# A change to a kernel

A Trainium2 kernel in raw Bass. Each change is traced through the code before it is run; then its result is given, and at the end why.

## The inputs

From the reference program:

~~~python
kernel_name = 'mk_gnn_ffn_d2_gnn_r16_0528b3'
~~~

The reference program's inputs, by name, type and shape:

~~~text
x: float32 [3125, 256]
src: int32 [50000]
dst: int32 [50000]
edge_type_16: int32 [50000]
edge_weight1: float32 [50000, 1]
L0_gnn_weight: float32 [16, 256, 256]
L0_ffn_gate_w: float32 [256, 16]
L0_ffn_gate_b: float32 [16]
L0_ffn_w1: float32 [16, 256, 512]
L0_ffn_w2: float32 [16, 256, 512]
L0_ffn_w3: float32 [16, 512, 256]
L1_gnn_W1: float32 [256, 256]
L1_gnn_a_src1: float32 [8, 32]
L1_gnn_a_dst1: float32 [8, 32]
L1_gnn_b1: float32 [256]
L1_gnn_W2: float32 [256, 256]
L1_gnn_a_src2: float32 [8, 32]
L1_gnn_a_dst2: float32 [8, 32]
L1_gnn_b2: float32 [256]
L1_ffn_sW1: float32 [256, 256]
L1_ffn_sb1: float32 [256]
L1_ffn_sW2: float32 [256, 128]
L1_ffn_sb2: float32 [128]
L1_ffn_sW3: float32 [128, 256]
L1_ffn_sb3: float32 [256]
L1_ffn_eW1: float32 [4, 256, 128]
L1_ffn_eb1: float32 [4, 128]
L1_ffn_eW2: float32 [4, 128, 64]
L1_ffn_eb2: float32 [4, 64]
L1_ffn_eW3: float32 [4, 64, 256]
L1_ffn_eb3: float32 [4, 256]
L1_ffn_gW: float32 [256, 4]
L1_ffn_gb: float32 [4]
~~~

## The kernel

This version passes the check below. Parts that the changes do not touch are left out, as marked.

~~~python
from contextlib import ExitStack
from itertools import islice
import concourse.bass as bass
from concourse import mybir
F32 = mybir.dt.float32
BF16 = mybir.dt.bfloat16
F32R = mybir.dt.float32r
I32 = mybir.dt.int32
U32 = mybir.dt.uint32
ALU = mybir.AluOpType
ACT = mybir.ActivationFunctionType
AX = mybir.AxisListType.X
P = 128
N = 3125
NT = 25
NP = NT * P
E = 50000
EW = 2 * P
ET = 196
S = 224
NS = NT + 1
SU = ET + NT
D = 256
R = 16
BIG = 1.0e30
CH = 8
CC = 2 * CH
NG4 = 4
NCH = S // CH
# ... lines 30 to 33 left out
MT = (2 * NP + R * (P - 1)) // P
# ... lines 35 to 42 left out
        self.sem = sem
        self.n = 0
    def put(self, ins):
        ins.then_inc(self.sem, 1)
        self.n += 1
        return self.n
def weave(*chains):
    chains = list(chains)
    while chains:
        for g in list(chains):
            if next(g, chains) is chains:
                chains.remove(g)
def none():
    return iter(())
def build(nc, a, out):
    with ExitStack() as ctx:
        def sb(name, shape, dt=F32):
            return ctx.enter_context(nc.sbuf_tensor(name, shape, dt))
        def sem(name):
            return ctx.enter_context(nc.semaphore(name))
        def sems(name, n):
            return [sem(f"{name}{i}") for i in range(n)]
        def dram(name, shape, dt=F32):
            return nc.dram_tensor(name, shape, dt, kind="Internal").ap()
        vec, act, ten, pool, sync = nc.vector, nc.scalar, nc.tensor, nc.gpsimd, nc.sync
        PS = ctx.enter_context(nc.psum_tensor("banks", [P, 8, 512], F32))
        B = [PS[:, i, :] for i in range(8)]
        XG = dram("xg", [MT * P, D])
        YG = dram("yg", [MT * P, D])
        TR = dram("tr", [NP * R, D])
        HT = [dram(f"ht{i}", [NP, ROW]) for i in range(2)]
        names = ("src", "dst", "rel", "nrm")
# ... lines 75 to 80 stand in the diff
        ident = sb("ident", [P, P])
        iorow = sb("iorow", [P, P])
        iocol = sb("iocol", [P, 1])
        iorowb = sb("iorowb", [P, P], BF16)
        onec = sb("onec", [P, 1])
# ... lines 86 to 92 left out
        dlT = sb("dlT", [P, 512])
# ... lines 94 to 101 left out
        with nc.sbuf_tensor("parts", [P, PARTS], F32R) as parts:
            pass
        arena = sb("arena", [P, ARENA])
        top = [0]
        def take(n, dt=F32):
            v = arena[:, top[0]:top[0] + n]
            top[0] += n
            assert top[0] <= ARENA, top[0]
            return v if dt == F32 else v.bitcast(dt)
        dv, ac, pl = Own(sem("own_dve")), Own(sem("own_act")), Own(sem("own_pool"))
        bar = sem("bar")
        d_out = sem("d_out")
        def arrive(eng):
            eng.drain().then_inc(bar, 1)
# ... lines 116 to 121 stand in the diff
        MV = {LN0: 0, LN1: NT, LN2: 2 * NT, LN3: 3 * NT}
        def pool_const():
            n = pl.put(pool.memset(ident[:, :], 0.0))
            pool.wait_ge(pl.sem, n)
            pool.affine_select(out=ident[:, :], in_=ident[:, :], compare_op=ALU.not_equal, fill=1.0, base=0,
                               pattern=[[-1, P]], channel_multiplier=1).then_inc(k_id, 1)
            pool.iota(ioi[:, :], [[1, P]], base=0, channel_multiplier=0).then_inc(k_io, 1)
            pool.iota(ioc[:, :], [[0, 1]], base=0, channel_multiplier=1).then_inc(k_io, 1)
            pool.iota(ios[:, :], [[P, 4]], base=0, channel_multiplier=1).then_inc(k_io, 1)
        def dve_const():
            vec.memset(X[:, NT - 1:NS, :], 0.0).then_inc(k_ok, 1)
            vec.memset(epsc[:, :], 1e-5).then_inc(k_ok, 1)
            vec.memset(onec[:, :], 1.0).then_inc(k_ok, 1)
            vec.wait_ge(k_io, 3)
# ... lines 136 to 142 stand in the diff
                sync.dma_start(X[:, t0:t1, :], a["x"][t0 * P:t1 * P, :].rearrange("(t p) d -> p t d", p=P)).then_inc(d_x[g], 16)
            sync.wait_ge(k_ok, 1)
            sync.dma_start(X[0:N - (NT - 1) * P, NT - 1, :], a["x"][(NT - 1) * P:N, :]).then_inc(d_x[NGR - 1], 16)
        def dve_norm(L, before, keep=None):
# ... lines 147 to 177 left out
        def pe_norm(L, keep=None, then=None):
# ... lines 179 to 191 left out
        def act_norm(L, then=None):
            for g in range(NGR + 1):
                if g < NGR:
                    act.wait_ge(mv_ok, MV[L] + (g + 1) * GT)
                    act.activation(rstd[:, g * GT:(g + 1) * GT], mv[:, g * GT:(g + 1) * GT, 1], ACT.Sqrt,
                                   bias=epsc[:, 0:1]).then_inc(sq_ok, 1)
# ... lines 198 to 211 left out
        whi, wlo = (parts[:, i * n:(i + 1) * n].rearrange("p (k r d) -> p k r d", k=2, r=R) for i in range(2))
# ... lines 213 to 215 left out
        padi = take(2 * EW, dt=I32)
        padf = take(EW)
        onesw = take(448)
        ones0 = take(P)
        upper0 = take(P)
        flagf = take(2)
        flagi = take(1, dt=I32)
        base_sort = top[0]
        stage = take(2 * R * D).rearrange("p (b n) -> p b n", b=2)
        wraw = stage.rearrange("p b n -> p (b n)").rearrange("p (k r d) -> p k r d", k=2, r=R)
        base1 = top[0]
        RW, RL = 125, 400
        ahead = [take(RL, dt=I32)[0:RW] for _ in range(2)]
        worse = take(RL)[0:RW]
        top[0] = base1
        fi = take(2, dt=I32)
        ff = take(2)
# ... lines 233 to 237 left out
        df = take(2)
        d128 = take(2)
        drow = take(EW)
        diag = take(2 * P).rearrange("p (g c) -> p g c", g=2)
# ... lines 242 to 246 left out
        dlb = pair(256, BF16)
# ... lines 248 to 258 stand in the diff
        rest = E - full
        tr_rows = TR.rearrange("(n r) d -> n (r d)", r=R)
        def sp_weights():
# ... lines 262 to 266 left out
            sync.dma_start(ahead[0], a["dst"].rearrange("(p j) -> p j", j=RL)).then_inc(d_ch, 16)
            sync.dma_start(ahead[1][0:RW - 1, :], a["dst"][1:E - RL + 1].rearrange("(p j) -> p j", j=RL)).then_inc(d_ch, 16)
            sync.dma_start(ahead[1][RW - 1:RW, 0:RL - 1], a["dst"][E - RL + 1:E].rearrange("(p j) -> p j", p=1)).then_inc(d_ch, 16)
            sync.dma_start(ahead[1][RW - 1:RW, RL - 1:RL], a["dst"][E - 1:E].rearrange("(p j) -> p j", p=1)).then_inc(d_ch, 16)
        def act_weights():
            for g in range(4):
                q = slice(4 * g, 4 * g + 4)
# ... lines 274 to 285 stand in the diff
                vec.tensor_tensor(wlo[:, :, q, :], wraw[:, :, q, :], whi[:, :, q, :].bitcast(F32), ALU.subtract).then_inc(wl_ok, 1)
# ... lines 287 to 299 stand in the diff
                pad = {"src": padi[0:1, 0:EW - rest], "rel": padi[0:1, 0:EW - rest],
                       "dst": padi[0:1, EW:2 * EW - rest], "nrm": padf[0:1, 0:EW - rest]}[k]
# ... lines 302 to 308 stand in the diff
            for j in range(8):
                m, b = 8 * i + j, j % 6
                if i == 0:
# ... lines 312 to 318 stand in the diff
                    ten.wait_ge(ev_ok, m - 5)
# ... lines 320 to 325 left out
                mm.then_inc(tm_ok, 1)
        def act_rows(i):
            if i > 1:
# ... lines 329 to 335 stand in the diff
        def sp_rows(i):
# ... lines 337 to 340 left out
        def dve_rows(i):
# ... lines 342 to 344 left out
            if i > 1:
                vec.wait_ge(tm_ok, 8 * (i - 1))
            n = dv.put(vec.tensor_copy(xhi[c], xs))
            vec.wait_ge(dv.sem, n)
            vec.tensor_tensor(xlo[c], xs, xhi[c].bitcast(F32), ALU.subtract).then_inc(xl_ok, 1)
# ... lines 350 to 357 left out
        recv = {k: (H if k == "nrm" else H.bitcast(I32))[0:RW, 0:4 * RL].rearrange("p (j k) -> p j k", k=4) for k in names}
# ... lines 359 to 365 stand in the diff
            eng.load([reg], flagi[0:1, 0:1])
            with eng.If_ne(reg, 0):
                body()
        def pool_sort():
            for k in names:
                pool.dma_start(raw[k], inputs[k].rearrange("(p j) -> p j", j=RL)).then_inc(s_in, 16)
            pool.iota(Vi, [[1, VB]], base=0, channel_multiplier=0).then_inc(s_io, 1)
            pool.wait_ge(s_pos, 5)
            pool.wait_ge(d_cp, 192)
# ... lines 375 to 382 left out
                pool.dma_start(SE[k].rearrange("t c -> (t c)")[0:E].rearrange("(p j) -> p j", j=RL), raw[k]).then_inc(s_se, 16)
# ... lines 384 to 390 stand in the diff
                ten.matmul(B[7][:, 0:448], upper0, H[:, c:c + 448], start=True, stop=True).then_inc(s_mm, 1)
        def dve_sort():
# ... lines 393 to 423 left out
            for n, k in enumerate(names):
# ... lines 425 to 441 stand in the diff
                for n, (src, dst) in enumerate(tabs):
# ... lines 443 to 445 left out
                    if n > 1:
                        ten.wait_ge(tb_ok, n - 1)
                    for g in range(4):
                        mm = ten.transpose(B[b][:, g * P:(g + 1) * P], src[:, g // 2, g % 2 * P:(g % 2 + 1) * P], ident[:, :])
                    mm.then_inc(e_pe, 1)
        def dve_tables(i):
            def step(ins):
# ... lines 453 to 462 stand in the diff
                vec.wait_ge(d_rw, 32)
# ... lines 464 to 470 stand in the diff
                    step(vec.tensor_scalar(junk[:, 0:ET], B[6][:, 0:ET], thr[:, g:g + 1], None, ALU.is_lt, ALU.add,
                                           accum_out=cnt0[:, g:g + 1]))
# ... lines 473 to 480 stand in the diff
                step(vec.tensor_copy(drow[0:1, :], B[7][0:1, 0:EW]))
                for m in doff:
                    dv.put(vec.tensor_scalar(doff[m][:, :], drow[0:1, 0:S], float(m), None, ALU.mult))
                for k in names:
                    vec.memset(rows[k][:, 1, :], 0.0 if k == "nrm" else 0).then_inc(ti_ok, 1)
                vec.memset(ne[:, :, 0:1], 1.0).then_inc(q_ok, 1)
                vec.memset(ne[:, :, EW:EW + 1], 1.0).then_inc(q_ok, 1)
                vec.wait_ge(d_rw, 160)
                vec.scalar_tensor_tensor(i1, rows["src"], float(R), rows["rel"], ALU.mult, ALU.add).then_inc(q_ok, 1)
                vec.tensor_copy(sf, rows["src"]).then_inc(q_ok, 1)
                for g in range(2):
                    vec.tensor_scalar(dl[:, g, :], rows["dst"][:, g, :], d128[:, g:g + 1], None, ALU.subtract).then_inc(q_ok, 1)
                vec.wait_ge(q_ok, 6)
                vec.tensor_copy(dlb, dl).then_inc(q_ok, 1)
                vec.tensor_tensor(ne[:, :, 1:EW], dl[:, :, 1:EW], dl[:, :, 0:EW - 1], ALU.not_equal).then_inc(q_ok, 1)
                vec.wait_ge(q_ok, 8)
                vec.tensor_scalar(rr, ne[:, :, 0:EW], -BIG, None, ALU.mult).then_inc(q_ok, 1)
            elif i == 7:
                for n, (src, dst) in enumerate(tabs):
                    vec.wait_ge(e_pe, 6 + n)
                    vec.tensor_copy(dst[:, :].rearrange("p (g s a) -> p g a s", g=2, a=2),
                                    B[6 + n % 2].rearrange("p (g a s) -> p g a s", g=2, a=2)).then_inc(tb_ok, 1)
# ... lines 503 to 509 stand in the diff
            for k in names:
                for g in range(2):
                    m = P if g == 0 else S - P
                    pool.indirect_dma_start(rows[k][0:m, g, :], None, SE[k],
                                            bass.IndirectOffsetOnAxis(ap=ti[0:m, g:g + 1], axis=0)).then_inc(d_rw, 16)
        def sp_tables(i):
            if i == 7:
                sync.wait_ge(q_ok, 9)
                for src, dst in ((rr, RD), (dlb, DLD)):
                    sync.dma_start(dst[0:P, :], src[:, 0, :]).then_inc(d_dl, 16)
                    sync.dma_start(dst[P:S, :], src[0:S - P, 1, :]).then_inc(d_dl, 16)
# ... lines 521 to 537 left out
        class Offsets:
# ... lines 539 to 542 left out
            def at(self, s):
                return self.eng.snap(self.regs[(s // CH) % 2][s % CH], min_val=0, max_val=self.most)
        rv, rm, rt, rp = bank(vec, "rv"), bank(vec, "rm"), bank(vec, "rt"), bank(ten, "rp")
        top[0] = base0
# ... lines 547 to 556 stand in the diff
            pool.wait_ge(d_tr[0], 32 * 13)
            pool.wait_ge(d_tr[1], 32 * 12)
            for s in range(SU):
                n = s % NG
                if s >= NG:
                    pool.wait_ge(gm_ok, s - NG + 1)
# ... lines 563 to 566 left out
        def pe_gather():
            ten.wait_ge(ev_ok, 8 * NT)
            for s in range(SU):
                n = s % NG
                ten.wait_ge(d_g[n], 32 * (s // NG + 1))
                ten.wait_ge(oh_r, 2 * s + 2)
                if s >= NG:
                    ten.wait_ge(ga_ok, s - NG + 1)
                ten.matmul(B[n][:, 0:D], OHr[:, n, 0, :], Gr[:, n, 0, :], start=True, stop=False)
# ... lines 576 to 582 stand in the diff
                    n = s % NG
                    if s >= NG:
                        vec.wait_ge(gm_ok, s - NG + 1)
                    for h in range(2):
# ... lines 587 to 592 stand in the diff
                        xo.load(q)
                    if q:
                        vec.wait_ge(ga_ok, q)
                    o = xf[:, bass.ds(xo.at(q), D)]
# ... lines 597 to 608 stand in the diff
        bb2 = [take(D) for _ in range(2)]
# ... lines 610 to 622 left out
        B5 = take(D)
# ... lines 624 to 628 left out
        posi = take(2 * NT, dt=I32).rearrange("p (k t) -> p k t", k=2)
# ... lines 630 to 642 left out
        both, seen, place = by_tile(R), by_tile(R, t=NT + 1), by_tile(R)
# ... lines 644 to 647 left out
        posf = take(2 * NT).rearrange("p (k t) -> p k t", k=2)
        upper = take(P)
        ones = take(P)
# ... lines 651 to 655 left out
        sil = [take(512) for _ in range(2)]
        hid = [take(512) for _ in range(2)]
        yst = [take(D) for _ in range(2)]
# ... lines 659 to 666 stand in the diff
        def flat(v):
# ... lines 668 to 672 left out
        def dve_softmax(x, w, tmp, nth):
            n = x.shape[1]
            step(vec.tensor_reduce(tmp[:, :, 0], x, AX, ALU.max))
            vec.tensor_tensor(x, x, tmp[:, :, 0:1].to_broadcast([P, n, w]), ALU.subtract).then_inc(ex_in, 1)
            vec.wait_ge(ex_ok, nth)
# ... lines 678 to 710 left out
        def pe_rank(b, t0, t1):
            n = t1 - t0
            ten.wait_ge(ru_ok, 2)
            ten.wait_ge(both_ok, b + 1)
            ten.matmul(B[2 + b][:, 0:n * R], upper, flat(both[:, t0:t1, :]), start=True, stop=False)
            ten.wait_ge(seen_ok, t1)
            ten.matmul(B[2 + b][:, 0:n * R], ones, flat(seen[:, t0:t1, :]), start=False, stop=True).then_inc(rk_ok, 1)
        def dve_routing():
            vec.memset(ones, 1.0).then_inc(ru_ok, 1)
            vec.memset(seen[:, 0, :], 0.0).then_inc(seen_ok, 1)
            dve_norm(LN1, lambda g: None, keep=XN)
# ... lines 722 to 728 stand in the diff
                                   float(P), None, ALU.mult))
            step(vec.tensor_tensor(cm3, cnt.rearrange("p (r o) -> p r o", o=1).to_broadcast([P, R, NT]), cm3, ALU.is_gt))
            step(vec.tensor_reduce(nt_, cm3, AX, ALU.add))
            step(vec.tensor_tensor_scan(ts_, ones[:, 0:R], nt_, 0.0, ALU.mult, ALU.add))
            step(vec.tensor_tensor(ts_, ts_, nt_, ALU.subtract))
            step(vec.scalar_tensor_tensor(place, rows_of(ts_, NT), float(P), place, ALU.mult, ALU.add))
# ... lines 735 to 741 stand in the diff
            step(vec.tensor_reduce(ej[0:1, 0:MT], cj[0:1], AX, ALU.add))
            n = dv.put(vec.tensor_scalar(ej[0:1, 0:MT], ej[0:1, 0:MT], -1.0, None, ALU.add))
            vec.memset(eji[0:1, MT:], 0).then_inc(ej_ok, 1)
            vec.wait_ge(dv.sem, n)
            vec.tensor_copy(eji[0:1, 0:MT], ej[0:1, 0:MT]).then_inc(ej_ok, 1)
# ... lines 747 to 750 left out
            for layer in range(2):
                wx, avb = wx2[layer], avb2[layer]
                for k in range(2):
                    for n in range(2):
                        step(vec.tensor_tensor(wtmp, wx[:, k, 0:D], avb[:, n, :], ALU.mult))
                        vec.tensor_reduce(wx[:, k, D + 8 * n:D + 8 * n + 8], wtmp.rearrange("p (h c) -> p h c", h=8), AX,
# ... lines 757 to 763 stand in the diff
            act_exp(lg[:, HALF:NT, :], 2)
        def pe_routing():
            def logits(i):
# ... lines 767 to 773 left out
                mm.then_inc(lg_ok, 1)
            pe_norm(LN1, keep=XN, then=logits)
# ... lines 776 to 788 stand in the diff
                    pool.indirect_dma_start(XG, bass.IndirectOffsetOnAxis(ap=posi[:, k, i:i + 1], axis=0), XN[:, i, :],
                                            None).then_inc(d_sc, 16)
        def sp_routing():
# ... lines 792 to 794 left out
            sync.dma_start(gbb, a["L0_ffn_gate_b"].rearrange("(o r) -> o r", o=1).to_broadcast([P, R])).then_inc(d_gw, 16)
            for layer in range(2):
                W, asrc, adst, bias = (a[f"L1_gnn_{n}{layer + 1}"] for n in ("W", "a_src", "a_dst", "b"))
                sync.dma_start(wx2[layer][:, :, 0:D], W.rearrange("(k p) c -> p k c", p=P)).then_inc(d_gp, 16)
                sync.dma_start(bb2[layer], bias.rearrange("(o c) -> o c", o=1).to_broadcast([P, D])).then_inc(d_gp, 16)
# ... lines 800 to 813 left out
            once(sb2, a["L1_ffn_sb2"].rearrange("(p o) -> p o", o=1), allow_slow_non_contiguous=True)
# ... lines 815 to 821 stand in the diff
        wv = [a[n].rearrange("e (k p) h -> p e k h", p=P) for n in ("L0_ffn_w1", "L0_ffn_w2", "L0_ffn_w3")]
# ... lines 823 to 831 left out
        def sp_grouped(j):
            b = j % NW
            if j >= NW:
# ... lines 835 to 841 stand in the diff
# ... lines 842 to 868 left out
        def pe_down(j):
# ... lines 870 to 875 left out
            for n, (x, w, h) in enumerate(terms):
# ... lines 877 to 883 stand in the diff
# ... lines 884 to 978 left out
        OT = [xtf[:, (4 + i) * CC * P // 2:(5 + i) * CC * P // 2].bitcast(BF16) for i in range(2)]
        hst = G[3].rearrange("p s c -> p (s c)")[:, 0:4 * ROW].rearrange("p (b c) -> p b c", b=4)
        SB = take(CC * 13, dt=BF16).rearrange("p (s c) -> p s c", c=26)
        OHb = [take(CC * P // 2, dt=BF16).rearrange("p (s c) -> p s c", c=P) for _ in range(2)]
# ... lines 983 to 988 left out
# ... lines 989 to 1004 stand in the diff
            def go(i):
                b = i % 4
                if i == 0:
                    ten.wait_ge(wx_ok, 8)
# ... lines 1009 to 1032 left out
        def pool_gat(L):
            for b in range(4):
                pool.wait_ge(d_ht[b], 16 * (L + 1) * (7, 6, 6, 6)[b])
            for c in range(NCH):
                for j in range(2 * steps_of(c)):
                    if c >= NG4 and j % 4 == 0:
                        pool.wait_ge(pr_ok, SU * L + (c - NG4) * CH + j // 2 + 2)
                    q = c * CC + j
                    pool.indirect_dma_start(G[c % NG4][:, j, :], None, HT[L],
                                            bass.IndirectOffsetOnAxis(ap=srcT[:, q:q + 1], axis=0)).then_inc(d_gat[c % NG4], 16)
        def sp_gat(L):
            for c in range(NCH):
# ... lines 1045 to 1047 left out
                sync.dma_start(rep[b], RD[c * CH:(c + 1) * CH, :].rearrange("s (o c) -> s o c", o=1)
# ... lines 1049 to 1056 stand in the diff
                act.wait_ge(*rows_in(L, c))
                if c:
# ... lines 1059 to 1081 stand in the diff
                    scores(q)
                if 0 <= n < NCH:
                    if n:
                        act.wait_ge(f_in, L * (NCH - 1) + n)
                        act.activation(fc, fc, ACT.Exp).then_inc(f_ok, 1)
# ... lines 1087 to 1094 stand in the diff
                ten.wait_ge(as_ok, k + 1)
                if c:
                    ten.wait_ge(sm_ok, k)
                for n in range(2):
                    t = ten.transpose(B[7][0:8 * CH, n * P:(n + 1) * P], AS[:, n * 8 * CH:(n + 1) * 8 * CH], ident[:, :])
                t.then_inc(sct_ok, 1)
# ... lines 1101 to 1107 stand in the diff
                    t = TB[:, bass.ds(to_.at(c * CH + j // 2), 48)]
                    mm = ten.matmul(B[4 + j // 8][:, 48 * (j % 8):48 * (j % 8) + 48], OT[b][:, j * P:(j + 1) * P], t,
                                    start=True, stop=True)
                mm.then_inc(e_ok, 1)
            def maxima(c):
                b, k = c % 2, L * NCH + c
                ten.wait_ge(scan_ok, k + 1)
                for n in range(2):
# ... lines 1116 to 1122 stand in the diff
                for j in range(CC):
# ... lines 1124 to 1128 left out
                mm.then_inc(mx_ok, 1)
# ... lines 1130 to 1141 left out
            for i in range(-2, NCH):
                c, n, q = i, i + 1, i + 2
                c_on, n_on, q_on = (0 <= k < NCH for k in (c, n, q))
# ... lines 1145 to 1157 left out
            def put(go, ready):
                ins = go()
                ins.wait_op(dv.sem, ready, "sem-ge")
                return ins
# ... lines 1162 to 1173 left out
        def dve_gat(L):
# ... lines 1175 to 1202 left out
            def adds(c, j0, j1):
                for j in range(j0, min(j1, steps_of(c))):
                    t = SU * L + c * CH + j
                    if c or j:
                        vec.wait_ge(ad_ok, t)
                    if j == 0 and "rescaled" in state:
                        vec.wait_ge(dv.sem, state["rescaled"])
                    o = ACC[:, bass.ds(ao_.at(c * CH + j), MSG)]
                    ins = vec.tensor_tensor(o, o, B[j % 4][:, 0:MSG], ALU.add)
                    ins.wait_op(pr_ok, t + 1, "sem-ge")
                    ins.then_inc(ad_ok, 1)
# ... lines 1214 to 1220 stand in the diff
                la = laT[:, c * CC:(c + 1) * CC].rearrange("p (s o) -> p s o", o=1)
# ... lines 1222 to 1224 left out
                vec.tensor_tensor(SM.rearrange("p (s a) h -> p s a h", a=2),
                                  B[7][:, EW:EW + P].rearrange("p (a s h) -> p s a h", a=2, h=8),
                                  la.rearrange("p (s a) o -> p s a o", a=2).to_broadcast([P, CH, 2, 8]),
                                  ALU.mult).then_inc(sm_ok, 1)
# ... lines 1229 to 1239 stand in the diff
                vec.wait_ge(mx_ok, k + 1)
                v = dv.put(vec.tensor_scalar(vp, pm[:, :, 8], -1.0, BIG, ALU.add, ALU.mult))
# ... lines 1242 to 1288 left out
            def open_sums(c):
                ao_.load(c * CH)
                if c:
                    vec.wait_ge(f_ok, L * (NCH - 1) + c)
                    vec.wait_ge(ad_ok, SU * L + c * CH)
# ... lines 1294 to 1298 left out
            for _ in thirds(lambda t: TB3[:, :, 16 * t:16 * t + 8], heads_of(tad), heads_of(ft), dv.sem, first):
                pass
            dv.n += 1
            for i in range(-2, NCH):
                c, n, q = i, i + 1, i + 2
# ... lines 1304 to 1310 stand in the diff
                    open_sums(n)
# ... lines 1312 to 1314 left out
        def dve_heads(g, done):
            t0 = g * GT
            vec.tensor_tensor(O[g % 3].rearrange("p t (h c) -> p (t h) c", c=32), acc3[:, t0 * 8:(t0 + GT) * 8, 0:32],
                              ft[:, t0 * 8:(t0 + GT) * 8].rearrange("p (n o) -> p n o", o=1).to_broadcast([P, 8 * GT, 32]),
                              ALU.mult).then_inc(done, 1)
# ... lines 1320 to 1525 left out
        def _(eng):
# ... lines 1527 to 1531 left out
            sp_routing()
# ... lines 1533 to 1539 stand in the diff
            sp_gat(1)
            sp_outputs()
        @block.gpsimd
        def _(eng):
# ... lines 1544 to 1563 left out
            meet(pool, 5)
# ... lines 1565 to 1574 stand in the diff
            act_moe()
# ... lines 1576 to 1591 left out
            for tc in range(NTC + 1):
                if tc < NTC:
                    act_hidden(tc)
                if tc == 1:
# ... lines 1596 to 1602 stand in the diff
            arrive(ten)
# ... lines 1604 to 1630 left out
        def _(eng):
# ... lines 1632 to 1678 left out
~~~

## The check

Each version is built for the chip and then run in the instruction-level simulator with its race detector on. The run must end, and the outputs must be finite and agree with the reference within bounds. A version can fail by a data race, a semaphore race, a deadlock, NaN or inf, wrong values, a read of memory that it has not written, or a refusal by the build. The simulator fills memory that was never written with NaN and refuses most reads of bytes that still belong to an earlier tile.

## Change 1, to the kernel above

~~~diff
--- before.py
+++ after.py
@@ -75,6 +75,7 @@
         SE = {k: dram("se_" + k, [ET, EW], F32 if k == "nrm" else I32) for k in names}
         RD = dram("rd", [S, EW])
         DLD = dram("dld", [S, EW], BF16)
+        OHD, OTD = (dram(n, [NCH * P, CC * P], BF16) for n in ("ohd", "otd"))
         REC = dram("rec", [E, 4], I32)
         X = sb("X", [P, NS, D])
         XT = sb("XT", [P, 2, NP])
@@ -116,6 +117,8 @@
         def meet(eng, k):
             eng.wait_ge(bar, 4 * (k + 1))
         k_io, k_id, k_ok = sem("k_io"), sem("k_id"), sem("k_ok")
+        CONST, PADS, ONES, WORSE, FLAG, FIRSTS, DIAG, SHIFT, ZEROS = 6, 9, 11, 12, 13, 14, 16, 17, 18
+        IDENT, UPPER, LOW2 = 1, 2, 3
         d_x = sems("d_x", NGR)
         mv_ok, sq_ok, xn_ok, tp_ok, xt_ok = (sem(n) for n in ("mv_ok", "sq_ok", "xn_ok", "tp_ok", "xt_ok"))
         LN0, LN1, LN2, ELU, LN3 = (NT * k for k in range(5))
@@ -136,7 +139,7 @@
             vec.tensor_copy(iorow[:, :], ioi[:, :]).then_inc(k_ok, 1)
             vec.tensor_copy(iorowb[:, :], ioi[:, :]).then_inc(k_ok, 1)
             vec.tensor_copy(iocol[:, :], ioc[:, :]).then_inc(k_ok, 1)
-            vec.wait_ge(k_ok, 6)
+            vec.wait_ge(k_ok, CONST)
         def sp_x():
             for g in range(NGR):
                 t0, t1 = g * GT, min(g * GT + GT, NT - 1)
@@ -248,11 +251,10 @@
         ne, rr = pair(2 * (EW + 1)), pair(512)
         tabs = [(i1, idx1T), (sf, srcT), (rows["nrm"], nrmT), (dl, dlT), (ne[:, :, 1:EW + 1], laT)]
         d_w, d_tr = sems("d_w", 4), sems("d_tr", 2)
-        wh_ok, wl_ok, wp_ok = sem("wh_ok"), sem("wl_ok"), sem("wp_ok")
-        pad_ok, d_cp, d_ch, worse_ok, up_ok = (sem(n) for n in ("pad_ok", "d_cp", "d_ch", "worse_ok", "up_ok"))
+        wh_ok, wl_ok = sem("wh_ok"), sem("wl_ok")
+        d_cp, d_ch = sem("d_cp"), sem("d_ch")
         xl_ok, tm_ok, ev_ok = sem("xl_ok"), sem("tm_ok"), sem("ev_ok")
-        e_pe, e_dv, flag_ok, z_ok, ti_ok, d_rw, d_dl = (sem(n) for n in ("e_pe", "e_dv", "flag_ok", "z_ok", "ti_ok",
-                                                                             "d_rw", "d_dl"))
+        e_pe, ti_ok, d_rw, d_dl = (sem(n) for n in ("e_pe", "ti_ok", "d_rw", "d_dl"))
         tb_ok, q_ok = sem("tb_ok"), sem("q_ok")
         inputs = {"src": a["src"], "dst": a["dst"], "rel": a["edge_type_16"], "nrm": a["edge_weight1"].rearrange("e o -> (e o)")}
         full = (ET - 1) * EW
@@ -274,12 +276,12 @@
                 act.wait_ge(d_w[g], 32)
                 act.copy(whi[:, :, q, :], wraw[:, :, q, :]).then_inc(wh_ok, 1)
         def dve_pads():
-            vec.memset(padi[0:1, 0:EW], 0).then_inc(pad_ok, 1)
-            vec.memset(padi[0:1, EW:2 * EW], 1000000).then_inc(pad_ok, 1)
-            vec.memset(padf[0:1, :], 0.0).then_inc(pad_ok, 1)
+            vec.memset(padi[0:1, 0:EW], 0).then_inc(k_ok, 1)
+            vec.memset(padi[0:1, EW:2 * EW], 1000000).then_inc(k_ok, 1)
+            vec.memset(padf[0:1, :], 0.0).then_inc(k_ok, 1)
         def dve_weights():
-            vec.memset(onesw, 1.0).then_inc(e_dv, 1)
-            vec.memset(ones0, 1.0).then_inc(e_dv, 1)
+            vec.memset(onesw, 1.0).then_inc(k_ok, 1)
+            vec.memset(ones0, 1.0).then_inc(k_ok, 1)
             for g in (0, 1, 3):
                 q = slice(4 * g, 4 * g + 4)
                 vec.wait_ge(wh_ok, g + 1)
@@ -287,13 +289,13 @@
             vec.wait_ge(d_ch, 64)
             n = dv.put(vec.tensor_tensor(worse, ahead[0], ahead[1], ALU.is_gt))
             vec.wait_ge(dv.sem, n)
-            vec.tensor_reduce(flagf[0:RW, 0:1], worse, AX, ALU.max).then_inc(worse_ok, 1)
+            vec.tensor_reduce(flagf[0:RW, 0:1], worse, AX, ALU.max).then_inc(k_ok, 1)
         def pool_weights():
             n = pl.put(pool.memset(upper0, 1.0))
             pool.wait_ge(pl.sem, n)
             pool.affine_select(out=upper0, in_=upper0, compare_op=ALU.is_gt, fill=0.0, base=0, pattern=[[1, P]],
-                               channel_multiplier=-1).then_inc(up_ok, 1)
-            pool.wait_ge(pad_ok, 3)
+                               channel_multiplier=-1).then_inc(k_id, 1)
+            pool.wait_ge(k_ok, PADS)
             for k in names:
                 pool.dma_start(SE[k][0:ET - 1, :], inputs[k][0:full].rearrange("(t c) -> t c", c=EW)).then_inc(d_cp, 16)
                 pool.dma_start(SE[k][ET - 1:ET, 0:rest], inputs[k][full:E].rearrange("(t c) -> t c", t=1)).then_inc(d_cp, 16)
@@ -302,7 +304,7 @@
                 pool.dma_start(SE[k][ET - 1:ET, rest:EW], pad).then_inc(d_cp, 16)
             q = slice(8, 12)
             pool.wait_ge(wh_ok, 3)
-            pool.tensor_tensor(wlo[:, :, q, :], wraw[:, :, q, :], whi[:, :, q, :].bitcast(F32), ALU.subtract).then_inc(wp_ok, 1)
+            pool.tensor_tensor(wlo[:, :, q, :], wraw[:, :, q, :], whi[:, :, q, :].bitcast(F32), ALU.subtract).then_inc(k_id, 1)
         def pe_rows(i):
             c = i % 2
             ten.wait_ge(xl_ok, i + 1)
@@ -312,7 +314,7 @@
                     if j == 5:
                         ten.wait_ge(xt_ok, LN0 + NT)
                     if j == 4:
-                        ten.wait_ge(wp_ok, 1)
+                        ten.wait_ge(k_id, LOW2)
                     elif j % 2 == 0:
                         ten.wait_ge(wl_ok, (1, 2, 0, 3)[j // 2])
                 if j > 5:
@@ -329,7 +331,7 @@
                 act.wait_ge(d_tr[i % 2], 32 * (i // 2))
             if i == 0:
                 act.wait_ge(wl_ok, 3)
-                act.wait_ge(wp_ok, 1)
+                act.wait_ge(k_id, LOW2)
             for j in range(8):
                 act.wait_ge(tm_ok, 8 * i + j + 1)
                 act.copy(stage[:, i % 2, j * 512:(j + 1) * 512], B[j % 6][:, :]).then_inc(ev_ok, 1)
@@ -359,7 +361,7 @@
         s_in, s_rec, s_back, s_se, s_io, s_hi, s_mm, s_pos, s_raw, s_wd = (sem("sort_" + n) for n in (
             "in", "rec", "back", "se", "io", "hist", "mm", "pos", "raw", "used"))
         def unsorted(eng, body):
-            eng.wait_ge(flag_ok, 1)
+            eng.wait_ge(k_ok, FLAG)
             eng.wait_ge(d_tr[0], 64)
             eng.wait_ge(d_tr[1], 64)
             reg = eng.alloc_register("unsorted")
@@ -384,7 +386,7 @@
             pool.wait_ge(s_se, 64)
             pool.memset(flagf[:, 1:2], 0.0)
         def pe_sort():
-            ten.wait_ge(up_ok, 1)
+            ten.wait_ge(k_id, UPPER)
             for t, c in enumerate(range(0, VB, 448)):
                 ten.wait_ge(s_hi, RL) if t == 0 else ten.wait_ge(s_wd, t)
                 ten.matmul(B[6][:, 0:448], ones0, H[:, c:c + 448], start=True, stop=True)
@@ -425,17 +427,16 @@
                 vec.tensor_copy(raw[k], recv[k][:, :, n]).then_inc(s_raw, 1)
         def pe_tables(i):
             if i == 2:
-                ten.wait_ge(worse_ok, 1)
-                ten.wait_ge(e_dv, 2)
+                ten.wait_ge(k_ok, WORSE)
                 ten.matmul(B[7][0:1, 0:1], flagf[0:RW, 0:1], ones0[0:RW, 0:1], start=True, stop=True).then_inc(e_pe, 1)
             elif i == 3:
                 unsorted(ten, pe_sort)
             elif i == 4:
-                ten.wait_ge(e_dv, 4)
+                ten.wait_ge(k_ok, DIAG)
                 for g in range(2):
                     ten.matmul(B[6][:, g * P:(g + 1) * P], ones0, diag[:, g, :], start=True, stop=True).then_inc(e_pe, 1)
             elif i == 5:
-                ten.wait_ge(e_dv, 5)
+                ten.wait_ge(k_ok, SHIFT)
                 for g in range(2):
                     ten.matmul(B[7][0:1, g * P:(g + 1) * P], df[:, g:g + 1], ident[:, :], start=True, stop=True).then_inc(e_pe, 1)
             elif i == 7:
@@ -453,10 +454,10 @@
                 vec.wait_ge(dv.sem, dv.put(ins))
             if i == 2:
                 vec.wait_ge(e_pe, 1)
-                vec.tensor_copy(flagi[0:1, :], B[7][0:1, 0:1]).then_inc(flag_ok, 1)
+                vec.tensor_copy(flagi[0:1, :], B[7][0:1, 0:1]).then_inc(k_ok, 1)
             elif i == 3:
                 unsorted(vec, dve_sort)
-                vec.memset(fi, 1000000).then_inc(z_ok, 1)
+                vec.memset(fi, 1000000).then_inc(k_ok, 1)
                 n0 = dv.put(vec.tensor_copy(sio, ios[:, 0:2]))
                 vec.wait_ge(dv.sem, n0)
                 n1 = dv.put(vec.tensor_scalar(thr, sio, float(P), float(P), ALU.mult, ALU.add))
@@ -464,7 +465,7 @@
                 step(vec.tensor_copy(ff, fi))
                 step(vec.scalar_tensor_tensor(ff, sio, float(P), ff, ALU.mult, ALU.add))
                 for g in range(2):
-                    vec.tensor_scalar(diag[:, g, :], ident[:, :], ff[:, g:g + 1], None, ALU.mult).then_inc(e_dv, 1)
+                    vec.tensor_scalar(diag[:, g, :], ident[:, :], ff[:, g:g + 1], None, ALU.mult).then_inc(k_ok, 1)
             elif i == 4:
                 vec.wait_ge(e_pe, 3)
                 for g in range(2):
@@ -473,8 +474,8 @@
                 step(vec.tensor_scalar(tf, cnt0, -1.0, 0.0, ALU.add, ALU.max))
                 vec.tensor_copy(ti, tf).then_inc(ti_ok, 1)
                 step(vec.tensor_tensor(df, sio, tf, ALU.subtract))
-                vec.tensor_scalar(df, df, float(NT), None, ALU.min).then_inc(e_dv, 1)
-                vec.wait_ge(e_dv, 5)
+                vec.tensor_scalar(df, df, float(NT), None, ALU.min).then_inc(k_ok, 1)
+                vec.wait_ge(k_ok, SHIFT)
                 dv.put(vec.tensor_scalar(d128, df, float(P), None, ALU.mult))
             elif i == 5:
                 vec.wait_ge(e_pe, 5)
@@ -503,7 +504,7 @@
         def pool_tables():
             unsorted(pool, pool_sort)
             pool.wait_ge(d_cp, 192)
-            pool.wait_ge(z_ok, 1)
+            pool.wait_ge(k_ok, FIRSTS)
             pool.dma_start(fi[:, 0:1], SE["dst"][0:P, 0:1], allow_slow_non_contiguous=True).then_inc(d_rw, 16)
             pool.dma_start(fi[0:ET - P, 1:2], SE["dst"][P:ET, 0:1], allow_slow_non_contiguous=True).then_inc(d_rw, 16)
             pool.wait_ge(ti_ok, 5)
@@ -547,10 +548,14 @@
         Gr = take(NG * 2 * D).rearrange("p (n a d) -> p n a d", n=NG, a=2)
         zer = take(D)
         OHr = take(NG * 2 * P).rearrange("p (n a d) -> p n a d", n=NG, a=2)
+        MKH, MKT = ([take(CC * P // 2, dt=BF16).rearrange("p (s c) -> p s c", c=P) for _ in range(2)] for _ in range(2))
+        d_rep, d_ot, d_oh = sems("d_rep", 2), sems("d_ot", 2), sems("d_oh", 2)
+        MASKED = 16 * NCH // 2
+        mh_ok, mt_ok = sem("mh_ok"), sem("mt_ok")
         xf = X[:, :, :].rearrange("p t d -> p (t d)")
         xo = Offsets(vec, rv, D, (NS - 1) * D)
         d_g = sems("d_g", NG)
-        d_zg, zr_ok, oh_r, gm_ok, ga_ok = (sem(n) for n in ("d_zg", "zr_ok", "oh_r", "gm_ok", "ga_ok"))
+        d_zg, oh_r, gm_ok, ga_ok = (sem(n) for n in ("d_zg", "oh_r", "gm_ok", "ga_ok"))
         def pool_gather():
             pool.wait_ge(tb_ok, 1)
             pool.wait_ge(tm_ok, 8 * NT)
@@ -576,7 +581,7 @@
                 ten.matmul(B[n][:, 0:D], OHr[:, n, 1, :], Gr[:, n, 1, :], start=False, stop=True).then_inc(gm_ok, 1)
         def dve_gather():
             vec.wait_ge(tm_ok, 8 * NT)
-            vec.memset(zer, 0.0).then_inc(zr_ok, 1)
+            vec.memset(zer, 0.0).then_inc(k_ok, 1)
             vec.wait_ge(tb_ok, 4)
             for s in range(SU + LAG):
                 if s < SU:
@@ -587,6 +592,10 @@
                         q = 2 * s + h
                         vec.tensor_scalar(OHr[:, n, h, :], iorow[:, :], dlT[:, q:q + 1], nrmT[:, q:q + 1], ALU.is_equal,
                                           ALU.mult).then_inc(oh_r, 1)
+                if s % 7 == 6 and s // 7 < NCH:
+                    c = s // 7
+                    vec.wait_ge(d_rep[c % 2], 16 * (c // 2 + 1))
+                    vec.tensor_scalar(MKT[c % 2], MKT[c % 2], iocol[:, 0:1], None, ALU.is_equal).then_inc(mt_ok, 1)
                 if s >= LAG:
                     q = s - LAG
                     if q % CH == 0:
@@ -597,12 +606,44 @@
                     ins = vec.tensor_tensor(o, o, B[q % NG][:, 0:D], ALU.add)
                     ins.wait_op(gm_ok, q + 1, "sem-ge")
                     ins.then_inc(ga_ok, 1)
+        def act_masks():
+            act.wait_ge(tm_ok, 8 * NT)
+            act.wait_ge(tb_ok, 4)
+            for c in range(NCH):
+                b = c % 2
+                if c > 1:
+                    act.wait_ge(d_oh[b], 16 * (c // 2))
+                for j in range(CC):
+                    q = c * CC + j
+                    v = ac.put(act.activation(MKH[b][:, j, :], iorow[:, :], ACT.Abs, scale=-1.0, bias=dlT[:, q:q + 1]))
+                act.wait_ge(ac.sem, v)
+                act.activation(MKH[b], MKH[b], ACT.Relu, scale=-1.0, bias=onec[:, 0:1]).then_inc(mh_ok, 1)
         def sp_gather():
-            sync.wait_ge(zr_ok, 1)
-            for k in range(MT // 5):
-                sync.wait_ge(gm_ok, 13 * k + 13)
+            def zero(k):
                 sync.dma_start(XG[k * 5 * P:(k * 5 + 5) * P, :].rearrange("(t p) d -> p t d", p=P),
                                zer.rearrange("p (o d) -> p o d", o=1).to_broadcast([P, 5, D])).then_inc(d_zg, 16)
+            def rows_of_masks(c):
+                if c > 1:
+                    sync.wait_ge(d_ot[c % 2], 16 * (c // 2))
+                sync.dma_start(MKT[c % 2], DLD[c * CH:(c + 1) * CH, :].rearrange("s c -> (s c)").rearrange("(o n) -> o n", o=1)
+                               .to_broadcast([P, CC * P])).then_inc(d_rep[c % 2], 16)
+            def keep(c):
+                rows_c = slice(c * P, (c + 1) * P)
+                sync.wait_ge(mh_ok, c + 1)
+                sync.dma_start(OHD[rows_c, :], MKH[c % 2]).then_inc(d_oh[c % 2], 16)
+                sync.wait_ge(mt_ok, c + 1)
+                sync.dma_start(OTD[rows_c, :], MKT[c % 2]).then_inc(d_ot[c % 2], 16)
+            sync.wait_ge(k_ok, ZEROS)
+            sync.wait_ge(d_dl, 64)
+            for c in range(NCH):
+                if c:
+                    sync.wait_ge(gm_ok, 7 * c - 1)
+                rows_of_masks(c)
+                if c % 2 == 0 and c // 2 < MT // 5:
+                    zero(c // 2)
+                if c:
+                    keep(c - 1)
+            keep(NCH - 1)
         LATER = ARENA - 5600
         top[0] = LATER
         wx2 = [take(2 * 272).rearrange("p (k c) -> p k c", k=2) for _ in range(2)]
@@ -659,8 +700,8 @@
         assert top[0] <= LATER, (top[0], LATER)
         d_gw, d_sc, d_fw = sem("d_gw"), sem("d_sc"), sem("d_fw")
         d_gp = sem("d_gp")
-        lg_ok, ru_ok, ex_in, ex_ok, both_ok, rk_ok, seen_ok, cn_ok, pos_ok, ej_ok, wx_ok, b5_ok = (sem(n) for n in (
-            "lg_ok", "ru_ok", "ex_in", "ex_ok", "both_ok", "rk_ok", "seen_ok", "cn_ok", "pos_ok", "ej_ok", "wx_ok", "b5_ok"))
+        lg_ok, ru_ok, ex_in, ex_ok, both_ok, rk_ok, seen_ok, ej_ok, wx_ok = (sem(n) for n in (
+            "lg_ok", "ru_ok", "ex_in", "ex_ok", "both_ok", "rk_ok", "seen_ok", "ej_ok", "wx_ok"))
         d_ew, d_xg, d_yg = sems("d_ew", NW), sems("d_xg", NW), sems("d_yg", 2)
         tn_ok, tc_ok, w3h_ok, w3_ok, u1_ok, u2_ok, si_ok, hd_ok, hh_ok, hl_ok, dn_ok, yo_ok, cb_ok = (sem(n) for n in (
             "tn_ok", "tc_ok", "w3h_ok", "w3_ok", "u1_ok", "u2_ok", "si_ok", "hd_ok", "hh_ok", "hl_ok", "dn_ok", "yo_ok", "cb_ok"))
@@ -722,7 +763,7 @@
             vec.wait_ge(d_gw, 32)
             dve_route(0, 0, HALF)
             dve_route(1, HALF, NT)
-            vec.wait_ge(cn_ok, 1)
+            vec.wait_ge(rk_ok, 3)
             n = dv.put(vec.tensor_copy(cnt, B[4][:, 0:R]))
             cm3 = cmp_[:, 0:NT * R].rearrange("p (r t) -> p r t", r=R)
             step(vec.tensor_scalar(cm3, iorow[:, 0:NT].rearrange("p (o t) -> p o t", o=1).to_broadcast([P, R, NT]),
@@ -735,7 +776,7 @@
             for k in range(2):
                 step(vec.tensor_tensor(oh2[k], oh2[k], place, ALU.mult))
                 step(vec.tensor_reduce(posf[:, k, :], oh2[k], AX, ALU.add))
-            vec.tensor_copy(posi, posf).then_inc(pos_ok, 1)
+            vec.tensor_copy(posi, posf).then_inc(ej_ok, 1)
             cj = cmp_.rearrange("p (j r) -> p j r", r=R)
             step(vec.tensor_tensor(cj[0:1], ts_[0:1].rearrange("p (o r) -> p o r", o=1).to_broadcast([1, MT, R]),
                                    iorow[0:1, 0:MT].rearrange("p (j o) -> p j o", o=1).to_broadcast([1, MT, R]), ALU.is_le))
@@ -757,7 +798,7 @@
                                           ALU.add).then_inc(wx_ok, 1)
                         vec.wait_ge(wx_ok, 4 * layer + 2 * k + n + 1)
             dv.put(vec.memset(tad[:, NT * 8:], 0.0))
-            vec.memset(B5[0:8, :], 0.0).then_inc(b5_ok, 1)
+            vec.memset(B5[0:8, :], 0.0).then_inc(wx_ok, 1)
         def act_routing():
             act_norm(LN1)
             act_exp(lg[:, 0:HALF, :], 1)
@@ -776,13 +817,13 @@
             pe_rank(0, 0, HALF)
             pe_rank(1, HALF, NT)
             ten.wait_ge(seen_ok, NT + 1)
-            ten.matmul(B[4][:, 0:R], ones, seen[:, NT, :], start=True, stop=True).then_inc(cn_ok, 1)
+            ten.matmul(B[4][:, 0:R], ones, seen[:, NT, :], start=True, stop=True).then_inc(rk_ok, 1)
         def pool_routing():
             n = pl.put(pool.memset(upper, 1.0))
             pool.wait_ge(pl.sem, n)
             pool.affine_select(out=upper, in_=upper, compare_op=ALU.is_gt, fill=0.0, base=0, pattern=[[1, P]],
                                channel_multiplier=-1).then_inc(ru_ok, 1)
-            pool.wait_ge(pos_ok, 1)
+            pool.wait_ge(ej_ok, 1)
             pool.wait_ge(d_zg, 16 * (MT // 5))
             for i in range(NT):
                 for k in range(2):
@@ -815,7 +856,7 @@
             once(eb1, a["L1_ffn_eb1"].rearrange("e p -> p e"), allow_slow_non_contiguous=True)
             once(eb2[0:64], a["L1_ffn_eb2"].rearrange("e p -> p e"), allow_slow_non_contiguous=True)
         def sp_last_rows():
-            sync.wait_ge(b5_ok, 1)
+            sync.wait_ge(wx_ok, 9)
             sync.dma_start(B5[0:4, :], a["L1_ffn_eb3"]).then_inc(d_fw, 16)
             sync.dma_start(B5[4:5, :], a["L1_ffn_sb3"].rearrange("(o c) -> o c", o=1)).then_inc(d_fw, 16)
         rsp = [[sync.alloc_register(f"rs{k}_{i}") for i in range(16)] for k in range(2)]
@@ -835,7 +876,7 @@
                 sync.wait_ge(tn_ok, j - NW + 1)
             sync.dma_start(XGt[b], XG[j * P:(j + 1) * P, :]).then_inc(d_xg[b], 16)
         def sp_moe():
-            sync.wait_ge(ej_ok, 2)
+            sync.wait_ge(ej_ok, 3)
             for j in range(NW):
                 sp_tile(j)
             sync.wait_ge(d_sc, 32 * NT)
@@ -877,7 +918,7 @@
                 mm = ten.matmul(B[4 + c][:, 0:D], x[c][:, h * P:(h + 1) * P], w[c][:, h, :], start=(n == 0), stop=(n == 11))
             mm.then_inc(dn_ok, 1)
         def pe_moe():
-            ten.wait_ge(ej_ok, 2)
+            ten.wait_ge(ej_ok, 3)
             pe_turn_rows(0)
             for j in range(MT):
                 if j + 1 < MT:
@@ -989,16 +1030,17 @@
         ao_ = Offsets(vec, rv, MSG, (NS - 1) * MSG)
         tb_ = Offsets(vec, rt, 48, (NS - 1) * 48)
         to_ = Offsets(ten, rp, 48, (NS - 1) * 48)
-        d_rep, d_ot, d_gat, d_ht = sems("d_rep", 2), sems("d_ot", 2), sems("d_gat", NG4), sems("d_ht", 4)
+        d_gat, d_ht = sems("d_gat", NG4), sems("d_ht", 4)
         pm_ok, p2_ok, pj_ok, one_ok = (sem(n) for n in ("pm_ok", "p2_ok", "pj_ok", "one_ok"))
         as_ok, sct_ok, scan_ok, back_ok, sm_ok, sb_ok, mx_ok, vv_ok, sp_ok, ee_ok, e_ok, x_in, x_ok = (sem(n) for n in (
             "as_ok", "sct_ok", "scan_ok", "back_ok", "sm_ok", "sb_ok", "mx_ok", "vv_ok", "sp_ok", "ee_ok", "e_ok", "x_in", "x_ok"))
-        w_ok, f_in, f_ok, pr_ok, ad_ok, ob_ok, oh_ok, ot_ok = (sem(n) for n in (
-            "w_ok", "f_in", "f_ok", "pr_ok", "ad_ok", "ob_ok", "oh_ok", "ot_ok"))
+        w_ok, f_in, f_ok, pr_ok, ad_ok, oh_ok = (sem(n) for n in ("w_ok", "f_in", "f_ok", "pr_ok", "ad_ok", "oh_ok"))
         nm_ok, el_in, el_ok, hd4_ok, at_ok = (sem(n) for n in ("nm_ok", "el_in", "el_ok", "hd4_ok", "at_ok"))
         def rows_in(L, c):
             per_layer = (7 * 256, 7 * 256, 7 * 256, 6 * 256 + 160)[c % NG4]
             return d_gat[c % NG4], L * per_layer + c // NG4 * 256 + (160 if c == NCH - 1 else 256)
+        def masks_in(L, c, queue):
+            return queue[c % 2], MASKED + 16 * (L * NCH // 2 + c // 2 + 1)
         def steps_of(c):
             return min(CH, SU - c * CH)
         def pe_project(L):
@@ -1049,8 +1091,11 @@
                                .to_broadcast([CH, 8, EW])).then_inc(d_rep[b], 16)
                 if c > 1:
                     sync.wait_ge(e_ok, k - 1)
-                sync.dma_start(OT[b], DLD[c * CH:(c + 1) * CH, :].rearrange("s c -> (s c)").rearrange("(o n) -> o n", o=1)
-                               .to_broadcast([P, CC * P])).then_inc(d_ot[b], 16)
+                sync.dma_start(OT[b], OTD[c * P:(c + 1) * P, :]).then_inc(d_ot[b], 16)
+                if c > 1:
+                    sync.wait_ge(oh_ok, k - 1)
+                    sync.wait_ge(mx_ok, k - 1)
+                sync.dma_start(OHb[b], OHD[c * P:(c + 1) * P, :].rearrange("p (s c) -> p s c", c=P)).then_inc(d_oh[b], 16)
         def act_gat(L):
             def scores(c):
                 k = L * NCH + c
@@ -1059,23 +1104,12 @@
                     act.wait_ge(sct_ok, k)
                 act.copy(AS.rearrange("p (a s h) -> p s a h", a=2, h=8),
                          G[c % NG4][:, :, MSG:ROW].rearrange("p (s a) h -> p s a h", a=2)).then_inc(as_ok, 1)
-            def masks(c):
-                b, k = c % 2, L * NCH + c
-                if c > 1:
-                    act.wait_ge(oh_ok, k - 1)
-                    act.wait_ge(mx_ok, k - 1)
-                for j in range(CC):
-                    q = c * CC + j
-                    v = ac.put(act.activation(OHb[b][:, j, :], iorow[:, :], ACT.Abs, scale=-1.0, bias=dlT[:, q:q + 1]))
-                act.wait_ge(ac.sem, v)
-                act.activation(OHb[b], OHb[b], ACT.Relu, scale=-1.0, bias=onec[:, 0:1]).then_inc(ob_ok, 1)
             def widen(c):
                 b, k = c % 2, L * NCH + c
-                act.wait_ge(ob_ok, k + 1)
+                act.wait_ge(*masks_in(L, c, d_oh))
                 if c > 1:
                     act.wait_ge(pr_ok, SU * L + CH * (c - 1))
                 act.copy(OH[b], OHb[b]).then_inc(oh_ok, 1)
-            masks(0)
             for i in range(-2, NCH):
                 n, q = i + 1, i + 2
                 if 0 <= q < NCH:
@@ -1087,8 +1121,6 @@
                     widen(n)
                     act.wait_ge(x_in, L * NCH + n + 1)
                     act.activation(EX[n % 2], EE, ACT.Exp).then_inc(x_ok, 1)
-                if q + 1 < NCH and q >= 0:
-                    masks(q + 1)
         def pe_gat(L):
             def scores(c):
                 k = L * NCH + c
@@ -1101,7 +1133,7 @@
             def expand(c):
                 b, k = c % 2, L * NCH + c
                 ten.wait_ge(sp_ok, k + 1)
-                ten.wait_ge(ot_ok, k + 1)
+                ten.wait_ge(*masks_in(L, c, d_ot))
                 if c:
                     ten.wait_ge(ee_ok, k)
                 for j in range(CC):
@@ -1116,7 +1148,7 @@
                     t = ten.transpose(B[7][:, EW + n * 8 * CH:EW + (n + 1) * 8 * CH], SC[:, n * P:(n + 1) * P],
                                       ident[0:8 * CH, 0:8 * CH])
                 t.then_inc(back_ok, 1)
-                ten.wait_ge(ob_ok, k + 1)
+                ten.wait_ge(*masks_in(L, c, d_oh))
                 ten.wait_ge(sb_ok, k + 1)
                 if c:
                     ten.wait_ge(vv_ok, k)
@@ -1214,7 +1246,7 @@
                     yield
             def ends(c):
                 k = L * NCH + c
-                vec.wait_ge(d_rep[c % 2], 16 * (L * NCH // 2 + c // 2 + 1))
+                vec.wait_ge(*masks_in(L, c, d_rep))
                 vec.wait_ge(sct_ok, k + 1)
                 vec.tensor_tensor_scan(SC, rep[c % 2], B[7][0:8 * CH, 0:EW], -BIG, ALU.add, ALU.max).then_inc(scan_ok, 1)
                 yield
@@ -1229,11 +1261,6 @@
                 yield
                 vec.wait_ge(sm_ok, k + 1)
                 yield from thirds(lambda t: SB[:, :, (0, 9, 17)[t]:(8, 17, 25)[t]], SM, SM, sb_ok, 0)
-            def across(c):
-                k = L * NCH + c
-                vec.wait_ge(d_ot[c % 2], 16 * (L * NCH // 2 + c // 2 + 1))
-                vec.tensor_scalar(OT[c % 2], OT[c % 2], iocol[:, 0:1], None, ALU.is_equal).then_inc(ot_ok, 1)
-                yield
             def values(c):
                 k = L * NCH + c
                 pm = B[6][:, 0:9 * CH].rearrange("p (s c) -> p s c", c=9)
@@ -1304,7 +1331,7 @@
                 c_on, n_on, q_on = (0 <= k < NCH for k in (c, n, q))
                 weave(tables(n) if n_on else none(), adds(c, 0, 4) if c_on else none())
                 scan = ends(q) if q_on else none()
-                weave(islice(scan, 2), adds(c, 4, 8) if c_on else none(), across(q) if q_on else none())
+                weave(islice(scan, 2), adds(c, 4, 8) if c_on else none())
                 weave(weights_of(n) if n_on else none(), scan)
                 weave(weigh(n) if n_on else none(), values(q) if q_on else none())
                 if n_on:
@@ -1533,7 +1560,6 @@
             sp_moe()
             sp_project(0)
             meet(sync, 2)
-            sync.wait_ge(d_dl, 64)
             sp_gat(0)
             sp_project(1)
             meet(sync, 4)
@@ -1565,10 +1591,11 @@
             pool_last_norm()
         @block.scalar
         def _(eng):
-            act.wait_ge(k_ok, 6)
+            act.wait_ge(k_ok, CONST)
             act_norm(LN0)
             act_weights()
             act_transform()
+            act_masks()
             arrive(act)
             meet(act, 0)
             act_routing()
@@ -1596,7 +1623,7 @@
                     act_gate_rows()
         @block.tensor
         def _(eng):
-            ten.wait_ge(k_id, 1)
+            ten.wait_ge(k_id, IDENT)
             pe_norm(LN0)
             pe_transform()
             pe_gather()
~~~

### Trace

1. The hunks in order.
 - DRAM `OHD` and `OTD` are added, each [3584, 2048] BF16.
 - `k_ok` absorbs `pad_ok`, `e_dv`, `worse_ok`, `flag_ok`, `z_ok` and `zr_ok`. `k_id` absorbs `up_ok` and `wp_ok`.
 - The gather phase gains `MKH` and `MKT` (two buffers each), `mh_ok`, `mt_ok` and `act_masks`. Its Vector loop gains one step per 7 trips, and `sp_gather` is rewritten.
 - `cn_ok` goes into `rk_ok`, `pos_ok` into `ej_ok`, and `b5_ok` into `wx_ok`.
 - `d_rep`, `d_ot` and `d_oh` now start in the gather phase with base `MASKED`.
 - `sp_gat` loads `OT` and `OHb` ready made. `masks` and `across` go. The `d_dl` wait moves earlier.

2. Do the `k_ok` numbers hold?
 - `dve_const` gives 3 memsets and 3 copies, so 6. Pads make 9, `onesw` and `ones0` make 11, and the `worse` reduction makes 12.
 - The flag copy makes 13, the `fi` memset 14, the two `diag` writes 16, the `df` min 17 and `zer` 18.
 - These equal CONST, PADS, ONES, WORSE, FLAG, FIRSTS, DIAG, SHIFT and ZEROS.
 - All increments come from Vector, which the Trainium skill's PSUM page calls a strict FIFO queue, so each value names one instruction. The calls to `dve_pads` and `dve_weights` are left out; the printed definitions are in the matching order.
 - PE lost `e_dv` 2, but `ten.wait_ge(k_ok, WORSE)` stands above 11 and covers `ones0`.

3. `k_id`: `ident` makes 1, `upper0` makes 2 and the Pool `wlo` makes 3, all on Pool. The waits are IDENT 1, UPPER 2 and LOW2 3. Each waiter needs every increment up to its number, so the counts agree.

4. The merged routing semaphores.
 - `rk_ok`: two `pe_rank` calls, then the count matmul, give 3, and Vector waits 3.
 - `ej_ok`: `posi` is first (Pool waits 1), then the `eji` memset and copy reach 3. SP and PE wait 3.
 - `wx_ok`: eight reductions, each waited by Vector, then `B5` makes 9. PE still waits 8 and SP waits 9.
 - Hidden waits on these names cannot be checked; the printed ones agree.

5. Gather, SP side.
 - c=0: ZEROS (18) and `d_dl` 64 are met, then the `MKT[0]` load and `zero(0)` go out.
 - c=1: `gm_ok` 6, load `MKT[1]`, then `keep(0)` waits `mh_ok` 1 and `mt_ok` 1.
 - c=2: `gm_ok` 13 and `d_ot[0]` 16, load `MKT[0]`, `zero(1)`, `keep(1)`.
 - c=27: `gm_ok` 188, `d_ot[1]` 208, `keep(26)`, then `keep(27)`.
 - MT is 8432 // 128 = 65, so 13 zeros at c = 0, 2 .. 24 give `d_zg` 208, which is what Pool waits for.

6. Can Vector and SP lock? At s = 7c+6 Vector waits for load c, which needs `gm_ok` 7c-1. Vector has by then waited `gm_ok` 7c+7-NG itself and issued adds through s-LAG-1, so PE may reach min(7c+7, 7c+6-LAG+NG), well above 7c-1. The other need, `keep(c-2)`, uses `mt_ok` c-1, raised at s = 7(c-2)+6. The last step is s=195, inside SU=221. No cycle.

7. Buffer turns in the gather.
 - `MKT[b]`: the load is followed by Vector's `d_rep` wait, the `is_equal`, `mt_ok`, the store, and `d_ot` before the next load.
 - `MKH[b]`: Scalar waits `d_oh[b]` at 16*(c//2) for c > 1, and c=2 needs 16, exactly store 0. `act.wait_ge(ac.sem, v)` precedes the in-place Relu, which closes the read-after-write hazard the skill's VectorE page warns about.
 - `dlT` is the fourth table and `tb_ok` 4 is waited.
 - The first `MKT` load follows ZEROS, which Vector raises after `tm_ok` 200; Scalar waits `tm_ok` 200 itself.

8. Operand shapes: `MKT` is [P,16,128] while the source is [P,2048], and `OHD` takes a 3-D source. In the passing code `rep[b]`, two-dimensional in the scan, is filled from [CH,8,EW], so DMA operands of equal count can be accepted although their shapes differ. Vector on BF16 in SBUF and Scalar with a [P,1] bias are legal.

9. Bases: 14 transfers per parity give 224, which is `MASKED`. In layer 0, c=0 waits 240; in layer 1, c=27 waits 224 + 16*28 = 672. Every such wait needs all increments to date, even those of `keep(26)`, so no partial mix meets it.

10. Are the DRAM masks written before they are read? `OTD` rows 0 to 25 are covered by SP's own `d_ot` waits. Row 26 is read after `e_ok` of chunk 24, which PE raises after `d_ot[0]` ≥ 432 and so after the 224 of `keep(26)`. Row 27 is likewise covered through chunk 25. For `OHD`, rows to 25 are covered by `mh_ok` 28, and rows 26 and 27 by `oh_ok` of chunks 24 and 25. Closed.

11. `sp_gat`: the `OHb` load for c waits `oh_ok` k-1 and `mx_ok` k-1, the last readers of chunk c-2. `widen(c-2)` runs at i=c-3, and chunk c is first needed at i=c-2, so no cycle. PE `maxima` and Scalar `widen` both wait on `d_oh`; `expand` waits on `d_ot`. The removed `ob_ok` and `ot_ok` thus have successors.

12. Who waits for the tail stores of `keep(26)` and `keep(27)`? They read `MKH` and `MKT` in the arena. Scalar's largest `d_oh` wait is 208, SP's largest `d_ot` wait is 208, and the next waits are in `pe_gat(0)` and `act_gat(0)`. `top[0]` is reset for the routing and MoE tiles, so the bytes may be reused meanwhile. The Trainium skill's DMA page gives only the completion semaphore as a guarantee that the data has landed; it also says that when a later descriptor of the same engine and queue completes, an earlier one has finished reading. The layout lines and the `sp_gather` surroundings are left out, so the overlapping tile and its writer cannot be named.

13. The passing code has two similar tails: `zer` is waited only in `pool_routing`, and the `dlb` and `rr` stores only by `sync.wait_ge(d_dl, 64)` after the MoE phase. That does not prove the new tail safe; for `zer` it shows an arena source left in flight past a barrier without a visible fault. The question stays open as the main risk.

14. Weighing: counts, masks, turns and cycles close. The riskiest new access is the store of `MKH[1]` and `MKT[1]` in `keep(27)`. Its DRAM side is closed by the `MASKED` waits; its SBUF side rests on unprinted layout. A pass is the likelier forecast, with a data race on that tail the first alternative.

Verdict before the run: it passes the check (chance of passing: 58 in 100).

### Result

The version failed with a data race.

~~~text
RaceCondition: Single-core race (core 0)
WRITE(arena) without proper synchronization with prior op READ(arena) that updates d_oh0 to 224, but this WRITE only waited on d_oh0 >= 208. The prior op is SDMA packets on HWDGE queue of SP (qSPDynamicHW) engines 0,1,2,3,4,5,6,7,8,9,10,11,12,13,14,15 (#165 on engine 0).
Prior Instruction I-377 :  SP DMACopy wait:S[mh_ok]>=27 out=[dt.bfloat16@ohd_set+6815744:[[2048, 128], [1, 2048]]] in=[dt.bfloat16@arena_set+9728:[[68100, 128], [1, 2048]]] queue=qSPDynamicHW mode=Copy oob_is_err=True cce_op=AluOpType.bypass single_packet=False ant_dge_precooked=True  update:S[d_oh0]+=16
Current Instruction I-37674 : DVE TensorScalarPtr wait:S[own_dve]>=87 out=[dt.float32@arena_set+4858:[[34050, 128], [1, 256]]] in=[dt.float32@X_set+1280:[[6656, 128], [1, 256]], dt.float32@mv_set+10:[[50, 128], [1, 1]], dt.float32@rstd_set+5:[[25, 128], [1, 1]]] op0=AluOpType.subtract reverse0=False op1=AluOpType.mult reverse1=False apply_transpose=False is_tensor_scalar_addr=False is_scalar_tensor_tensor=False is_tensor_tensor_scan=False negate_second_output=False  update:S[xn_ok]++1
~~~

## Why change 1 failed

Another version passed the same check. Against the failing version:

~~~diff
--- before.py
+++ after.py
@@ -618,6 +618,9 @@
                     v = ac.put(act.activation(MKH[b][:, j, :], iorow[:, :], ACT.Abs, scale=-1.0, bias=dlT[:, q:q + 1]))
                 act.wait_ge(ac.sem, v)
                 act.activation(MKH[b], MKH[b], ACT.Relu, scale=-1.0, bias=onec[:, 0:1]).then_inc(mh_ok, 1)
+            for b in range(2):
+                act.wait_ge(d_oh[b], MASKED)
+                act.wait_ge(d_ot[b], MASKED)
         def sp_gather():
             def zero(k):
                 sync.dma_start(XG[k * 5 * P:(k * 5 + 5) * P, :].rearrange("(t p) d -> p t d", p=P),
~~~

The message names I-377, the store in `keep(26)`: it waits `mh_ok` 27, and its output offset 6815744 is 26·128·2048. It reads `MKH[0]` at BF16 offset 9728, which is float32 columns 4864 to 5887 of `arena`. I-37674 is the Vector normalize step of tile 5 (`X_set+1280`), the `dve_norm(LN1, lambda g: None, keep=XN)` call. It writes columns 4858 to 5113, so 250 columns overlap.

Each parity of `d_oh` ends the gather at 14·16 = 224. The last wait on `d_oh[0]` in `act_masks` is `act.wait_ge(d_oh[b], 16 * (c // 2))` at c = 26, for 208. Only that value reaches Vector, likely through `arrive(act)` and the barrier. The next wait on `d_oh[0]`, for 240, comes only in the later attention phase.

The repair's added lines wait for `MASKED`, 224, on both `d_oh` and both `d_ot` before `arrive(act)`. That covers the last stores from `MKH` and `MKT` and is a real cure. The deciding rule is the Trainium skill's, on its DMA page: a DMA's completion semaphore is the order an author has, and only its full count counts. A chip could store normalized rows as masks in `OHD`. How often it would do so is not run.

The trace in hindsight. Step 12 reached the place: no one waits for the tails of `keep(26)` and `keep(27)`. It left the matter open. Step 13 then drew comfort from `zer` and the `dlb` and `rr` stores. Those are other bytes, and a tail there that drew no report says nothing about `MKH`. Step 14 turned this into a pass.

The printed code was enough to suspect the fault: the masks are taken from the phase region after `top[0] = base0`, `top[0]` is moved again for the later tiles, and Vector starts routing with `keep=XN` before any wait that covers 224. The line that places `XN` is not printed, so that it overlaps `MKH[0]`, and in which columns, comes only from the message.

Step 14 ranked `keep(27)` as the riskiest; the message names `keep(26)`, and both are tails of the same kind. The passing version orders both. Step 6's "well above" was not shown, since `NG` and `LAG` are unprinted. The other recounted numbers (208, 224, 240, 432, 672, the `k_ok` totals) hold.

To carry over. When stores from double-buffered scratch are added at the end of a phase, compare the final semaphore total with the largest value waited before the barrier that frees the scratch. The turn waits inside the loop leave each buffer's last store uncovered.
